# A change to a kernel

A Trainium2 kernel in raw Bass. Each change is traced through the code before it is run; then its result is given, and at the end why.

## The inputs

From the reference program:

~~~python
kernel_name = 'mk_lm_tower_d2_tok_ids256_r4_2a8898'
~~~

The reference program's inputs, by name, type and shape:

~~~text
x: int32 [128, 128]
L0_tok_emb_2: float32 [125000, 64]
L0_tok_emb_3: float32 [125000, 64]
L0_tok_emb_4: float32 [125000, 64]
L0_attn_Wq: float32 [64, 64]
L0_attn_bq: float32 [64]
L0_attn_Wk: float32 [64, 64]
L0_attn_bk: float32 [64]
L0_attn_Wv: float32 [64, 64]
L0_attn_bv: float32 [64]
L0_ffn_route_id: int32 [64]
L0_ffn_Wi: float32 [128, 64]
L0_ffn_bi: float32 [128]
L0_ffn_Wr: float32 [2, 16, 128, 128]
L0_ffn_br: float32 [2, 16, 128]
L0_ffn_Ws: float32 [2, 1, 128, 128]
L0_ffn_bs: float32 [2, 1, 128]
L0_ffn_Wo: float32 [64, 128]
L0_ffn_bo: float32 [64]
L1_attn_w_qkv: float32 [64, 192]
L1_attn_b_qkv: float32 [192]
L1_attn_norm_g: float32 [64]
L1_attn_norm_b: float32 [64]
L1_attn_w_fc1: float32 [64, 192]
L1_attn_b_fc1: float32 [192]
L1_attn_w_fc2: float32 [192, 64]
L1_attn_b_fc2: float32 [64]
L1_ffn_Wq_pk: float32 [64, 512]
L1_ffn_pk_keys: float32 [2, 64, 8, 32]
L1_ffn_Wq: float32 [64, 512]
L1_ffn_keys_table: float32 [32768, 64]
L1_ffn_values_table: float32 [32768, 64]
L1_ffn_Wo: float32 [512, 64]
~~~

## The kernel

This version passes the check below. Parts that the changes do not touch are left out, as marked.

~~~python
import numpy as np
import concourse.bass as bass
from concourse import mybir
from contextlib import ExitStack
ACT = mybir.ActivationFunctionType
ALU = mybir.AluOpType
# ... lines 7 to 12 stand in the diff
PRIME, VOCAB = 31, 125000
HID, EXPERTS, GROUP = 128, 16, 2
ROUTES = SEQS // GROUP
EXPERT_ROW = 2 * HID + 2
HEAD_DIM = 16
MLP, MLP_HALF = 192, 96
HEADS, KEYS, KEY_DIM, TOP = 8, 64, 32, 16
EPS = 1e-5
MASKED = -1e30
REPLACED = -3.0e38
STAIRS = [(0, 1, 16), (1, 1, 8), (2, 1, 5), (3, 1, 4), (4, 1, 3), (5, 3, 2), (8, 8, 1)]
PAIRS = sum(n * m for _, n, m in STAIRS)
# ... lines 25 to 30 stand in the diff
    c = np.zeros((128, C_COLS), np.float32)
    c[:, C_ID:C_ID + 128] = np.eye(128)
    c[:, C_CAUSAL:C_CAUSAL + 128] = np.triu(np.full((128, 128), MASKED), 1)
    head = np.arange(DIM) // HEAD_DIM
    c[:DIM, C_BLOCK:C_BLOCK + DIM] = np.where(head[:, None] == head[None, :], 0.0, MASKED)
    c[:, C_IOTA:C_IOTA + PAIRS] = np.arange(PAIRS)
    for n, g in enumerate(GRAMS):
        c[g - 1:, C_GRAM + n] = 1.0 / (len(GRAMS) + 1)
# ... lines 39 to 46 stand in the diff
            return ctx.enter_context(nc.sbuf_tensor(name, shape, dt))
        def pb(name):
            return ctx.enter_context(nc.psum_tensor(name, [128, 512], F32))
        def sem(name):
            return ctx.enter_context(nc.semaphore(name))
        expert_table = nc.dram_tensor("expert_table", ((EXPERTS + 1) * 128, EXPERT_ROW), F32).ap()
        C = sb("C", [128, C_COLS])
        ident = C[:, C_ID:C_ID + 128]
        causal = C[:, C_CAUSAL:C_CAUSAL + 128]
# ... lines 56 to 68 left out
        keys_sb = sb("keys_sb", [128, 4, 4, KEYS])
        wq_sb = sb("wq_sb", [DIM, HEADS * DIM])
        wo_sb = sb("wo_sb", [DIM, HEADS, DIM])
# ... lines 72 to 76 left out
        quot = sb("quot", [SEQS, 3, TOK])
        index_all = sb("index_all", [TOK, SEQS + 3, INDEX_COLS], I32)
# ... lines 79 to 89 stand in the diff
        stats = sb("stats", [TOK, 6])
# ... lines 91 to 106 left out
        probs = sb("probs", [TOK, TOK])
        rowsum = sb("rowsum", [TOK, 1])
        rsum = sb("rsum", [TOK, 1])
        probsT = sb("probsT", [TOK, TOK])
# ... lines 111 to 114 left out
        mixn = sb("mixn", [DIM, DIM])
        mixT = sb("mixT", [DIM, DIM])
        geluT = sb("geluT", [MLP_HALF, 2, TOK])
        qpkT = sb("qpkT", [128, 4, TOK])
        sims = sb("sims", [TOK, 2 * HEADS, KEYS])
        top = sb("top", [TOK, 2, 2, TOP])
        pos = sb("pos", [TOK, 2, TOP], U32)
        rest = sb("rest", [TOK, 2, KEYS])
        pairs = sb("pairs", [TOK, 2, PAIRS])
        pairs_rest = sb("pairs_rest", [TOK, PAIRS])
        best = sb("best", [TOK, TOP])
        best_pos = sb("best_pos", [TOK, TOP], U32)
        onehot = sb("onehot", [TOK, TOP, PAIRS])
        negbest = sb("negbest", [TOK, 1])
# ... lines 129 to 137 stand in the diff
        h3_cur = sb("h3_cur", [TOK, DIM])
        x4T_cur = sb("x4T_cur", [DIM, TOK])
        x4T = xnT[0:DIM, :]
        qhT = sb("qhT", [DIM, TOK])
        kvT = sb("kvT", [2 * DIM, TOK])
        v_rows = sb("v_rows", [TOK, DIM])
        b_max = sb("b_max", [TOK, 1])
        b_neg = sb("b_neg", [TOK, 1])
        b_probs = sb("b_probs", [TOK, TOK])
        b_sum = sb("b_sum", [TOK, 1])
        b_rsum = sb("b_rsum", [TOK, 1])
# ... lines 149 to 161 stand in the diff
        const_loaded = sem("const_loaded")
        consts_set = sem("consts_set")
        keys_cleared = sem("keys_cleared")
        hashed = sem("hashed")
        hashT_ready = sem("hashT_ready")
        experts_ready = sem("experts_ready")
        experts_stored = sem("experts_stored")
# ... lines 169 to 177 left out
        pT_ps_ready, pT_ready, attn_ps_ready = sem("pT_ps_ready"), sem("pT_ready"), sem("attn_ps_ready")
        hid_ps_ready, hid_ready, ffn_ps_ready = sem("hid_ps_ready"), sem("hid_ready"), sem("ffn_ps_ready")
        qkv1_ps_ready, qkv1_ready = sem("qkv1_ps_ready"), sem("qkv1_ready")
        mix_ps_ready, mixmax_ready, mix_ready = sem("mix_ps_ready"), sem("mixmax_ready"), sem("mix_ready")
        mixn_ready, mixT_ps_ready, mixT_ready = sem("mixn_ready"), sem("mixT_ps_ready"), sem("mixT_ready")
        xf_ps_ready = sem("xf_ps_ready")
        fc1_ps_ready, gelu_ready, mlp_ps_ready = sem("fc1_ps_ready"), sem("gelu_ready"), sem("mlp_ps_ready")
        qpk_ps_ready, qpk_ready = sem("qpk_ps_ready"), sem("qpk_ready")
# ... lines 186 to 198 stand in the diff
            if not isinstance(count, int):
                eng.sem_inc(held, 1)
# ... lines 201 to 207 left out
        def _(sp):
# ... lines 209 to 218 stand in the diff
                    q = h % 4
# ... lines 220 to 226 stand in the diff
            with sp.Fori(0, SEQS) as s:
                store(s)
            sp.wait_ge(out_stored, 16 * SEQS)
            sp.wait_ge(experts_stored, 16)
        @block.gpsimd
        def _(pool):
# ... lines 233 to 235 left out
            def token_rows(s, first=False):
# ... lines 237 to 240 left out
                for n, table in enumerate((emb2, emb3, emb4)):
# ... lines 242 to 267 stand in the diff
                return nc.scalar.activation(dst, src, ACT.Copy)
            def layer_std(s, n):
                wait(act, var_ready, s * LAYER_NORMS + n + 1)
                nc.scalar.activation(std[:, :], mv[:, 1:2], ACT.Sqrt, bias=eps).then_inc(std_ready, 1)
# ... lines 272 to 274 left out
            def front(s, step):
# ... lines 276 to 279 left out
                elif step == 2:
                    wait(act, qkv_ps_ready, s + 1)
                    copy(qkT[:, :, :], front_b[0:DIM, 0:2 * TOK].rearrange("p (a t) -> p a t", a=2))
                    copy(v0[:, :], front_b[:, 256:256 + DIM]).then_inc(qkv_ready, 1)
                elif step == 4:
                    wait(act, negmax_ready, s + 1)
                    nc.scalar.activation(probs[:, :], front_a[:, 128:256], ACT.Exp, bias=negmax[:, :],
# ... lines 287 to 293 stand in the diff
                    transposed(s, 1)
                elif step in (9, 10, 11):
                    n = step - 9
                    wait(act, hid_ps_ready, 3 * s + n + 1)
                    bias = {} if n == 0 else {"bias": expert_w[:, 2 * HID + n - 1:2 * HID + n]}
# ... lines 299 to 303 left out
                elif step == 15:
                    wait(act, qkv1_ps_ready, s + 1)
                    copy(kv1[:, :], front_b[:, 0:128])
                    copy(q1T[:, :], front_b[0:DIM, 128:256]).then_inc(qkv1_ready, 1)
                elif step == 17:
                    wait(act, mixmax_ready, s + 1)
                    nc.scalar.activation(mix[:, :], front_a[0:DIM, 128:128 + DIM], ACT.Exp, bias=negmax[0:DIM, :],
# ... lines 311 to 317 stand in the diff
                    wait(act, xnT_ps_ready, s * LAYER_NORMS + 4)
# ... lines 319 to 327 left out
                    transposed(s, 4)
# ... lines 329 to 392 stand in the diff
            def moments(src):
                dve.drain()
                v.bn_stats(stats[:, :], src)
                dve.drain()
# ... lines 397 to 402 left out
            def negated_max(scores, high, low, scale):
                v.reduce_max(high, scores, AX.X)
                dve.drain()
                return v.tensor_scalar(low, high, -scale, None, ALU.mult)
            def front(s, step):
# ... lines 408 to 451 left out
                elif step == 24:
                    wait(dve, mlp_ps_ready, s + 1)
                    v.tensor_tensor(mlp_sum[:, :], x3[:, :], front_b[:, 384:384 + DIM], ALU.add)
                    dve.drain()
                    v.tensor_tensor(h3[:, :], h2[:, :], mlp_sum[:, :], ALU.add)
# ... lines 457 to 467 stand in the diff
                    dve.drain()
                    for a in range(2):
# ... lines 470 to 476 stand in the diff
                        v.max(top[:, a, 0, 8:16], rest[:, a, :])
                    dve.drain()
                    for a in range(2):
# ... lines 480 to 503 stand in the diff
                    v.tensor_tensor(onehot[:, :, :], best_pos[:, :].unsqueeze(2).broadcast_to([TOK, TOP, PAIRS]),
                                    iota.unsqueeze(1).broadcast_to([TOK, TOP, PAIRS]), ALU.is_equal)
                    dve.drain()
                    v.tensor_tensor(onehot[:, :, :], onehot[:, :, :], pairs[:, 1, :].unsqueeze(1).broadcast_to([TOK, TOP, PAIRS]), ALU.mult)
                elif step == 3:
                    dve.drain()
                    with nc.allow_low_precision(reason="one row number and zeros: exact"):
                        v.tensor_reduce(row_index[:, h, :], onehot[:, :, :], AX.X, ALU.add).then_inc(index_ready, 1)
                    wait(dve, expbest_ready, n + 1)
# ... lines 513 to 523 stand in the diff
                    dve.drain()
                    v.tensor_scalar(b_norm[:, :], b_probs[:, :], b_rsum[:, :], None, ALU.mult).then_inc(b_norm_ready, 1)
# ... lines 526 to 537 stand in the diff
                    v.tensor_copy(x4T_cur[:, :], x4T_next[:, :]).then_inc(carried, 1)
                    dve.drain()
# ... lines 540 to 596 left out
            dve.drain().then_inc(experts_ready, 1)
            for step in range(FRONT_STEPS):
# ... lines 599 to 634 stand in the diff
            def transpose_norm(s, n, src):
                wait(pe, xn_ready, s * LAYER_NORMS + n + 1)
                nc.tensor.transpose(front_a[0:DIM, 0:TOK], src, ident).then_inc(xnT_ps_ready, 1)
            def front(s, step):
# ... lines 639 to 642 left out
                elif step == 2:
# ... lines 644 to 646 left out
                    mm(front_b[:, 256:256 + DIM], xnT[:, :], attn_w_sb[:, 2, :], start=True, stop=True).then_inc(qkv_ps_ready, 1)
                elif step == 3:
                    wait(pe, qkv_ready, s + 1)
# ... lines 650 to 656 stand in the diff
                elif step == 8:
# ... lines 658 to 672 left out
                elif step == 15:
                    wait(pe, xnT_ready, s * LAYER_NORMS + 3)
                    mm(front_b[:, 0:128], xnT[:, :], qkv_sb[:, DIM:3 * DIM], start=True, stop=True)
                    mm(front_b[0:DIM, 128:256], qkv_sb[:, 0:DIM], xnT[:, :], start=True, stop=True).then_inc(qkv1_ps_ready, 1)
                elif step == 16:
                    wait(pe, qkv1_ready, s + 1)
                    mm(front_a[0:DIM, 128:128 + DIM], kv1[:, 0:DIM], kv1[:, DIM:2 * DIM], start=True, stop=False)
# ... lines 680 to 686 stand in the diff
                elif step == 21:
# ... lines 688 to 699 left out
                elif step == 26:
                    wait(pe, xnT_ready, s * LAYER_NORMS + 5)
# ... lines 702 to 751 stand in the diff
                last = nc.tensor.transpose(front_a[:, 128 * n:128 * n + 128], hashes[:, n, :], ident)
# ... lines 753 to 776 stand in the diff
    a = {k: np.ascontiguousarray(v) for k, v in inputs.items()}
    def aug(w, b):
        return np.concatenate([w, b[None, :]], axis=0)
    arrays = {
# ... lines 781 to 790 left out
        "fc2": a["L1_attn_w_fc2"].reshape(2, MLP_HALF, DIM).transpose(1, 0, 2), "bfc2": a["L1_attn_b_fc2"][None, :],
# ... lines 792 to 798 stand in the diff
    args = [nc.dram_tensor(k, v.shape, mybir.dt.from_np(v.dtype), kind="ExternalInput").ap() for k, v in arrays.items()]
# ... lines 800 to 803 left out
~~~

## The check

Each version is built for the chip and then run in the instruction-level simulator with its race detector on. The run must end, and the outputs must be finite and agree with the reference within bounds. A version can fail by a data race, a semaphore race, a deadlock, NaN or inf, wrong values, a read of memory that it has not written, or a refusal by the build. The simulator fills memory that was never written with NaN and refuses most reads of bytes that still belong to an earlier tile. The race detector takes semaphore waits and drains, with what follows from them, as order. Queue order serves between TensorE's matmuls and transposes, except in the row-tile case below; on another engine it does not order a compute instruction's write after an earlier compute instruction's read, whatever the distance. It also counts as data races, when nothing orders them, two engines on one PSUM bank and 32-partition quadrant, reads included; two matmuls from different row tiles of one tiling mode into one bank and quadrant; and two Pool instructions in which different Q7 cores both read or both write the same 16 partitions, the cores being counted from each operand's start partition. A wait on an engine's compute instruction covers its earlier compute instructions. Most reads of SBUF or PSUM bytes last written under another tensor's name are refused, padding included.

## Change 1, to the kernel above

~~~diff
--- before.py
+++ after.py
@@ -7,6 +7,7 @@
 AX = mybir.AxisListType
 F32 = mybir.dt.float32
 I32 = mybir.dt.int32
+BF16 = mybir.dt.bfloat16
 U32 = mybir.dt.uint32
 SEQS, TOK, DIM = 128, 128, 64
 GRAMS = (2, 3, 4)
@@ -25,6 +26,17 @@
 STEPS = 4
 FRONT_STEPS = HEADS * STEPS
 INDEX_COLS = 4
+GATHERED = 6
+DENSE = HEADS - GATHERED
+SLOTS = KEYS * KEYS // 128
+GROUP_SLOTS = 2
+GROUP_COLS = GROUP_SLOTS * TOK
+GROUPS = SLOTS // GROUP_SLOTS
+NOT_RANKED = 64
+HEAD_A, HEAD_B = GATHERED, GATHERED + 1
+UNITS = [HEAD_B, 0, 1, 2, 3, HEAD_A, 4, 5]
+SUMS_AT = {0: 0, 1: 1, 2: 2, 3: 3, 4: 4, 6: 5}
+DIAGONALS_AT = {0: 1, 1: 2, 2: 3, 3: 4, 5: 5, 7: 0}
 C_ID, C_CAUSAL, C_BLOCK, C_IOTA, C_GRAM, C_PART, C_EPS = 0, 128, 256, 320, 320 + PAIRS, 323 + PAIRS, 324 + PAIRS
 C_COLS = 325 + PAIRS
 def constants():
@@ -39,8 +51,16 @@
     c[:, C_PART] = np.arange(128)
     c[:, C_EPS] = EPS
     return c
+def selections():
+    pair = np.arange(KEYS * KEYS)
+    m = np.zeros((2 * KEYS, KEYS * KEYS), np.float32)
+    m[pair % KEYS, pair] = 1.0
+    m[KEYS + pair // KEYS, pair] = 1.0
+    return m
+def key_numbers():
+    return np.tile(np.repeat(np.arange(KEYS, dtype=np.float32), TOP), (128, 1))
 def tower(nc, x, emb2, emb3, emb4, attn_w, wi_aug, route, wr, br, ws, bs, wo_ffn, bo, qkv_aug, norm_gb,
-          fc1_aug, fc2, bfc2, wq_pk, pk_keys, wq, kv_table, wo, const, out):
+          fc1_aug, fc2, bfc2, wq_pk, pk_keys, wq, kv_table, wo, const, sel, key_no, out):
     ctx = ExitStack()
     with ctx:
         def sb(name, shape, dt=F32):
@@ -79,11 +99,13 @@
         route_i = sb("route_i", [128, ROUTES], I32)
         route_f = sb("route_f", [128, ROUTES])
         route_ok = sb("route_ok", [128, ROUTES])
-        wr_sb = sb("wr_sb", [HID, 2, EXPERTS, HID])
+        rows = sb("rows", [TOK, GATHERED, TOP, 2 * DIM])
+        space = rows[:, :, :, :].rearrange("p h k d -> p (h k d)")
+        wr_sb = space[:, 0:2 * EXPERTS * HID].rearrange("p (l e c) -> p l e c", l=2, e=EXPERTS)
+        experts = space[:, 2 * EXPERTS * HID:2 * EXPERTS * HID + (EXPERTS + 1) * EXPERT_ROW].rearrange("p (e c) -> p e c", e=EXPERTS + 1)
         br_sb = sb("br_sb", [HID, 2, EXPERTS])
         ws_sb = sb("ws_sb", [HID, 2, HID])
         bs_sb = sb("bs_sb", [HID, 2])
-        experts = sb("experts", [HID, EXPERTS + 1, EXPERT_ROW])
         index_cur = sb("index_cur", [TOK, INDEX_COLS], I32)
         emb = sb("emb", [TOK, 3, DIM])
         expert_w = sb("expert_w", [HID, EXPERT_ROW])
@@ -129,9 +151,25 @@
         expbest = sb("expbest", [TOK, TOP])
         expsum = sb("expsum", [TOK, 1])
         rexp = sb("rexp", [TOK, 1])
-        weight = sb("weight", [TOK, HEADS, TOP])
-        row_index = sb("row_index", [TOK, HEADS, TOP], I32)
-        rows = sb("rows", [TOK, HEADS, TOP, 2 * DIM])
+        weight = sb("weight", [TOK, GATHERED, TOP])
+        row_index = sb("row_index", [TOK, GATHERED, TOP], I32)
+        table = sb("table", [128, DENSE, SLOTS, 2 * DIM])
+        sel_sb = sb("sel_sb", [2 * KEYS, SLOTS, 128])
+        sel_bf = sb("sel_bf", [2 * KEYS, SLOTS, 128], BF16)
+        key_no_f = sb("key_no_f", [TOK, KEYS, TOP])
+        key_no_bf = sb("key_no_bf", [TOK, KEYS, TOP], BF16)
+        pos_bf = sb("pos_bf", [TOK, 2, TOP], BF16)
+        rank_code = sb("rank_code", [TOK, 2, TOP], BF16)
+        selected = sb("selected", [TOK, PAIRS])
+        key_hot = sb("key_hot", [TOK, 2, KEYS, TOP], BF16)
+        key_code = sb("key_code", [TOK, 2, KEYS])
+        lnsum = sb("lnsum", [TOK, 1])
+        shift = sb("shift", [TOK, 1])
+        key_score = sb("key_score", [TOK, 2, KEYS])
+        scoreT = sb("scoreT", [2 * KEYS, DENSE, TOK])
+        codeT = sb("codeT", [2 * KEYS, DENSE, TOK], BF16)
+        pair_exp = sb("pair_exp", [128, 2, GROUP_COLS])
+        pair_weight = sb("pair_weight", [128, 2, GROUP_COLS])
         diag = sb("diag", [TOK, 2, TOP, TOK])
         h3_next = sb("h3_next", [TOK, DIM])
         x4T_next = sb("x4T_next", [DIM, TOK])
@@ -149,13 +187,16 @@
         b_norm = sb("b_norm", [TOK, TOK])
         b_probsT = sb("b_probsT", [TOK, TOK])
         headT = sb("headT", [DIM, TOK])
+        y_sum = sb("y_sum", [TOK, DIM])
         out_sb = sb("out_sb", [TOK, DIM])
         front_a, front_b = pb("front_a"), pb("front_b")
-        sim_ps = [pb("sim_ps0"), pb("sim_ps1")]
+        sim_ps = pb("sim_ps")
         kv_ps = pb("kv_ps")
-        score_ps = pb("score_ps")
+        dense_ps = pb("dense_ps")
         turn_ps = pb("turn_ps")
-        y_ps = pb("y_ps")
+        pair_ps = [pb("pair_ps0"), pb("pair_ps1")]
+        score_ps = turn_ps[:, 128:256]
+        y_ps = turn_ps[:, 64:128]
         loaded = sem("loaded")
         ids_loaded = sem("ids_loaded")
         experts_loaded = sem("experts_loaded")
@@ -186,13 +227,17 @@
         sim_ps_ready, sims_ready = sem("sim_ps_ready"), sem("sims_ready")
         best_ready, expbest_ready = sem("best_ready"), sem("expbest_ready")
         weight_ready, index_ready = sem("weight_ready"), sem("index_ready")
-        rows_loaded = [sem(f"rows_loaded{h}") for h in range(HEADS)]
+        rows_loaded = [sem(f"rows_loaded{h}") for h in range(GATHERED)]
         diag_ready, kv_done, qhT_ready = sem("diag_ready"), sem("kv_done"), sem("qhT_ready")
-        kvT_ready, b_scores_ready, v_ready = sem("kvT_ready"), sem("b_scores_ready"), sem("v_ready")
+        kvT_ready, v_ready, v_copied, y_added = sem("kvT_ready"), sem("v_ready"), sem("v_copied"), sem("y_added")
         b_neg_ready, b_probs_ready, b_norm_ready = sem("b_neg_ready"), sem("b_probs_ready"), sem("b_norm_ready")
         b_pT_ps_ready, b_pT_ready = sem("b_pT_ps_ready"), sem("b_pT_ready")
-        headT_ps_ready, headT_ready, y_ready = sem("headT_ps_ready"), sem("headT_ready"), sem("y_ready")
+        headT_ps_ready, headT_ready = sem("headT_ps_ready"), sem("headT_ready")
         q_ps_ready, sims_used, x4T_used = sem("q_ps_ready"), sem("sims_used"), sem("x4T_used")
+        score_code_ready, code_ps_ready, codeT_ready = sem("score_code_ready"), sem("code_ps_ready"), sem("codeT_ready")
+        pair_ps_ready, pair_exp_ready, pair_weight_ready = sem("pair_ps_ready"), sem("pair_exp_ready"), sem("pair_weight_ready")
+        dense_done, dense_set = [sem("dense_done_a"), sem("dense_done_b")], sem("dense_set")
+        tables_loaded, y_ps_ready = sem("tables_loaded"), sem("y_ps_ready")
         carried, out_ready, out_stored = sem("carried"), sem("out_ready"), sem("out_stored")
         def wait(eng, semaphore, count):
             eng.wait_ge(semaphore, count)
@@ -209,10 +254,15 @@
             sp.dma_start(C[:, :], const).then_inc(const_loaded, 16)
             sp.dma_start(ids[:, :], x).then_inc(ids_loaded, 16)
             sp.dma_start(route_i[:, :], route.partition_broadcast(128)).then_inc(ids_loaded, 16)
-            for dst, src in ((wr_sb, wr), (br_sb, br), (ws_sb, ws), (bs_sb, bs)):
-                sp.dma_start(dst[:], src).then_inc(experts_loaded, 16)
+            for dst, src in ((wr_sb, wr), (br_sb[:], br), (ws_sb[:], ws), (bs_sb[:], bs)):
+                sp.dma_start(dst, src).then_inc(experts_loaded, 16)
             for dst, src in SMALL_LOADS:
                 sp.dma_start(dst[:], src).then_inc(loaded, 16)
+            sp.dma_start(key_no_f[:, :, :], key_no.rearrange("p (k r) -> p k r", k=KEYS)).then_inc(tables_loaded, 16)
+            sp.dma_start(sel_sb[:, :, :], sel.rearrange("k (c p) -> k c p", p=128)).then_inc(tables_loaded, 16)
+            for d in range(DENSE):
+                head_table = kv_table[(GATHERED + d) * KEYS * KEYS:(GATHERED + d + 1) * KEYS * KEYS, :]
+                sp.dma_start(table[:, d, :, :], head_table.rearrange("(c p) d -> p c d", p=128)).then_inc(tables_loaded, 16)
             sp.wait_ge(keys_cleared, 1)
             for half in range(2):
                 for h in range(HEADS):
@@ -220,7 +270,7 @@
                     sp.dma_start(keys_sb[q * KEY_DIM:(q + 1) * KEY_DIM, half * 2 + h // 4, q, :],
                                  pk_keys[half, h, :, :]).then_inc(loaded, 16)
             sp.wait_ge(experts_ready, 1)
-            sp.dma_start(expert_table.rearrange("(e p) c -> p e c", p=128), experts[:]).then_inc(experts_stored, 16)
+            sp.dma_start(expert_table.rearrange("(e p) c -> p e c", p=128), experts).then_inc(experts_stored, 16)
             def store(s):
                 wait(sp, out_ready, s + 1)
                 sp.dma_start(out[bass.ds(s, 1), :, :].rearrange("a t d -> t (a d)"), out_sb[:, :]).then_inc(out_stored, 16)
@@ -242,26 +292,37 @@
                     gather(emb[:, n, :], table, index_cur[:, n:n + 1]).then_inc(emb_loaded, 16)
                 gather(expert_w[:, :], expert_table, index_cur[:, 3:4]).then_inc(expert_arrived, 16)
             def head_rows(s, h):
-                wait(pool, index_ready, s * HEADS + h + 1)
+                wait(pool, index_ready, s * GATHERED + h + 1)
                 for k in range(TOP):
                     gather(rows[:, h, k, :], kv_table, row_index[:, h, k:k + 1]).then_inc(rows_loaded[h], 16)
             pool.wait_ge(experts_stored, 16)
             token_rows(0, first=True)
             token_rows(1)
-            for h in range(HEADS):
+            for h in range(GATHERED):
                 head_rows(0, h)
             token_rows(2)
             with pool.Fori(0, SEQS - 2) as i:
-                for h in range(HEADS):
-                    wait(pool, kv_done, i * HEADS + h + 1)
+                for h in range(GATHERED):
+                    wait(pool, kv_done, i * GATHERED + h + 1)
                     head_rows(i + 1, h)
-                    if h == HEADS // 2 - 1:
+                    if h == GATHERED // 2 - 1:
                         token_rows(i + 3)
-            for h in range(HEADS):
-                wait(pool, kv_done, (SEQS - 2) * HEADS + h + 1)
+            for h in range(GATHERED):
+                wait(pool, kv_done, (SEQS - 2) * GATHERED + h + 1)
                 head_rows(SEQS - 1, h)
             pool.wait_ge(emb_loaded, 48 * (SEQS + 1))
             pool.wait_ge(expert_arrived, 16 * (SEQS + 1))
+        def dense_head(s, t):
+            return (0, s, t) if t < GROUPS else (1, s + 1, t - GROUPS)
+        def group_count(s, t):
+            return s * 2 * GROUPS + t + GROUPS + 1
+        class Kv:
+            def __init__(self, s, h):
+                if h < GATHERED:
+                    self.ps, self.done, self.count = kv_ps[:, 128 * (h % 2):128 * (h % 2) + TOK], kv_done, s * GATHERED + h + 1
+                else:
+                    d = h - GATHERED
+                    self.ps, self.done, self.count = dense_ps[:, 128 * d:128 * d + TOK], dense_done[d], s + 1
         @block.scalar
         def _(act):
             def copy(dst, src):
@@ -287,7 +348,7 @@
                                          scale=DIM ** -0.5, accum_out=rowsum[:, :]).then_inc(probs_ready, 1)
                 elif step == 5:
                     wait(act, pT_ps_ready, s + 1)
-                    copy(probsT[:, :], front_a[:, 256:384]).then_inc(pT_ready, 1)
+                    copy(probsT[:, :], front_a[:, 0:TOK]).then_inc(pT_ready, 1)
                 elif step == 7:
                     layer_std(s, 1)
                 elif step == 8:
@@ -311,7 +372,7 @@
                                          scale=HEAD_DIM ** -0.5, accum_out=rowsum[0:DIM, :]).then_inc(mix_ready, 1)
                 elif step == 18:
                     wait(act, mixT_ps_ready, s + 1)
-                    copy(mixT[:, :], front_a[0:DIM, 256:256 + DIM]).then_inc(mixT_ready, 1)
+                    copy(mixT[:, :], front_a[0:DIM, 0:DIM]).then_inc(mixT_ready, 1)
                 elif step == 20:
                     layer_std(s, 3)
                 elif step == 21:
@@ -329,64 +390,84 @@
                 elif step == 26:
                     wait(act, qpk_ps_ready, s + 1)
                     copy(qpkT[:, :, :], front_b[:, :].rearrange("p (a t) -> p a t", a=4)).then_inc(qpk_ready, 1)
-                elif step == 30:
-                    if not isinstance(s, int) or s > 0:
+                elif step in (29, 31):
+                    b = (step - 29) // 2
+                    if b == 0 and (not isinstance(s, int) or s > 0):
                         wait(act, sims_used, s)
-                    for b in range(2):
-                        wait(act, sim_ps_ready, 2 * s + b + 1)
-                        copy(sims[:, 8 * b:8 * b + 8, :], sim_ps[b][:, :].rearrange("p (a t) -> p a t", a=8)).then_inc(sims_ready, 1)
-            def select(s, h, step):
+                    wait(act, sim_ps_ready, 2 * s + b + 1)
+                    copy(sims[:, 8 * b:8 * b + 8, :], sim_ps[:, :].rearrange("p (a t) -> p a t", a=8)).then_inc(sims_ready, 1)
+            def select(s, u, step):
+                h = UNITS[u]
                 if step == 1:
-                    wait(act, best_ready, s * HEADS + h + 1)
-                    nc.scalar.activation(expbest[:, :], best[:, :], ACT.Exp, bias=negbest[:, :],
-                                         accum_out=expsum[:, :]).then_inc(expbest_ready, 1)
+                    wait(act, best_ready, s * HEADS + u + 1)
+                    last = nc.scalar.activation(expbest[:, :], best[:, :], ACT.Exp, bias=negbest[:, :],
+                                                accum_out=expsum[:, :])
+                    if h >= GATHERED:
+                        act.drain()
+                        last = nc.scalar.activation(lnsum[:, :], expsum[:, :], ACT.Ln)
+                    last.then_inc(expbest_ready, 1)
+                elif step == 3 and h >= GATHERED:
+                    wait(act, code_ps_ready, s * DENSE + (h == HEAD_A) + 1)
+                    copy(scoreT[:, h - GATHERED, :], sim_ps[:, 0:TOK])
+                    copy(codeT[:, h - GATHERED, :], sim_ps[:, TOK:2 * TOK]).then_inc(codeT_ready, 1)
+            def dense(s, t):
+                wait(act, pair_ps_ready, group_count(s, t))
+                nc.scalar.activation(pair_exp[:, t % 2, :], pair_ps[t % 2][:, 0:GROUP_COLS], ACT.Exp).then_inc(pair_exp_ready, 1)
             def diagonals(s, h, step, steps=STEPS):
                 if step == 0:
-                    wait(act, weight_ready, s * HEADS + h + 1)
+                    wait(act, weight_ready, s * GATHERED + h + 1)
                 for k in range(TOP // steps * step, TOP // steps * (step + 1)):
                     last = nc.scalar.activation(diag[:, h % 2, k, :], ident, ACT.Copy, scale=weight[:, h, k:k + 1])
                 if step == steps - 1:
                     last.then_inc(diag_ready, 1)
-            def back(s, h, step, last_seq=False):
-                n = s * HEADS + h
+            def back(s, u, step, last_seq=False):
+                n = s * HEADS + u
+                kv = Kv(s, UNITS[u])
                 if step == 0:
-                    wait(act, kv_done, n + 1)
-                    copy(kvT[:, :], kv_ps[:, 128 * (h % 2):128 * (h % 2) + TOK])
+                    wait(act, kv.done, kv.count)
                     wait(act, q_ps_ready, n + 1)
+                    copy(kvT[:, :], kv.ps)
                     copy(qhT[:, :], turn_ps[0:DIM, 384:512]).then_inc(kvT_ready, 1)
                 elif step == 1:
                     wait(act, v_ready, n + 1)
-                    copy(v_rows[:, :], turn_ps[:, 0:DIM])
+                    copy(v_rows[:, :], turn_ps[:, 0:DIM]).then_inc(v_copied, 1)
                     wait(act, b_neg_ready, n + 1)
-                    nc.scalar.activation(b_probs[:, :], score_ps[:, 0:TOK], ACT.Exp, bias=b_neg[:, :],
+                    nc.scalar.activation(b_probs[:, :], score_ps, ACT.Exp, bias=b_neg[:, :],
                                          scale=DIM ** -0.5, accum_out=b_sum[:, :]).then_inc(b_probs_ready, 1)
-                if h + 2 < HEADS:
-                    diagonals(s, h + 2, step)
-                elif not last_seq:
-                    diagonals(s + 1, h + 2 - HEADS, step)
+                if u in DIAGONALS_AT:
+                    h = DIAGONALS_AT[u]
+                    if h > 0:
+                        diagonals(s, h, step)
+                    elif not last_seq:
+                        diagonals(s + 1, h, step)
             act.wait_ge(const_loaded, 16)
             act.wait_ge(loaded, N_LOADED)
             for step in range(FRONT_STEPS):
                 front(0, step)
-            for h in range(HEADS):
+            for u in range(HEADS):
                 for step in range(STEPS):
-                    front(1, h * STEPS + step)
-                    select(0, h, step)
-            for h in range(2):
-                diagonals(0, h, 0, steps=1)
+                    front(1, u * STEPS + step)
+                    select(0, u, step)
+            diagonals(0, 0, 0, steps=1)
+            for t in range(GROUPS, 2 * GROUPS):
+                dense(-1, t)
             with act.Fori(0, SEQS - 2) as i:
-                for h in range(HEADS):
+                for u in range(HEADS):
                     for step in range(STEPS):
-                        front(i + 2, h * STEPS + step)
-                        select(i + 1, h, step)
-                        back(i, h, step)
-            for h in range(HEADS):
+                        front(i + 2, u * STEPS + step)
+                        dense(i, u * STEPS + step)
+                        select(i + 1, u, step)
+                        back(i, u, step)
+            for u in range(HEADS):
                 for step in range(STEPS):
-                    select(SEQS - 1, h, step)
-                    back(SEQS - 2, h, step)
-            for h in range(HEADS):
+                    dense(SEQS - 2, u * STEPS + step)
+                    select(SEQS - 1, u, step)
+                    back(SEQS - 2, u, step)
+            for u in range(HEADS):
                 for step in range(STEPS):
-                    back(SEQS - 1, h, step, last_seq=True)
+                    if u * STEPS + step < GROUPS:
+                        dense(SEQS - 1, u * STEPS + step)
+                    back(SEQS - 1, u, step, last_seq=True)
         @block.vector
         def _(dve):
             v = nc.vector
@@ -457,11 +538,16 @@
                     moments(h3[:, :])
                 elif step == 25:
                     normalize(s, 4, h3[:, :], xn[:, :])
-            def select(s, h, step):
-                n = s * HEADS + h
+            def dense(s, t):
+                wait(dve, pair_exp_ready, group_count(s, t))
+                v.scalar_tensor_tensor(pair_weight[:, t % 2, :], pair_ps[t % 2][:, GROUP_COLS:2 * GROUP_COLS],
+                                       float(-NOT_RANKED), pair_exp[:, t % 2, :], ALU.is_lt, ALU.mult).then_inc(pair_weight_ready, 1)
+            def select(s, u, step):
+                n = s * HEADS + u
+                h = UNITS[u]
                 part = [sims[:, h, :], sims[:, HEADS + h, :]]
                 if step == 0:
-                    if h == 0:
+                    if u == 0:
                         wait(dve, sims_ready, 2 * s + 2)
                     for a in range(2):
                         v.max(top[:, a, 0, 0:8], part[a])
@@ -470,7 +556,7 @@
                         v.max_index(pos[:, a, 0:8], top[:, a, 0, 0:8], part[a])
                     for a in range(2):
                         last = v.match_replace(rest[:, a, :], top[:, a, 0, 0:8], part[a], REPLACED)
-                    if h == HEADS - 1:
+                    if u == HEADS - 1:
                         last.then_inc(sims_used, 1)
                     dve.drain()
                     for a in range(2):
@@ -480,24 +566,35 @@
                         v.max_index(pos[:, a, 8:16], top[:, a, 0, 8:16], rest[:, a, :])
                 elif step == 1:
                     dve.drain()
-                    v.tensor_scalar(top[:, 0, 1, :], pos[:, 0, :], float(h * KEYS * KEYS), None, ALU.add)
-                    v.tensor_scalar(top[:, 1, 1, :], pos[:, 1, :], float(KEYS), None, ALU.mult)
-                    dve.drain()
+                    sums = 1
+                    if h < GATHERED:
+                        sums = 2
+                        v.tensor_scalar(top[:, 0, 1, :], pos[:, 0, :], float(h * KEYS * KEYS), None, ALU.add)
+                        v.tensor_scalar(top[:, 1, 1, :], pos[:, 1, :], float(KEYS), None, ALU.mult)
+                        dve.drain()
+                    else:
+                        v.tensor_copy(pos_bf[:, :, :], pos[:, :, :])
                     at = 0
                     for i0, ni, nj in STAIRS:
-                        v.tensor_tensor(pairs[:, :, at:at + ni * nj].rearrange("p a (i j) -> p a i j", i=ni),
-                                        top[:, 0, :, i0:i0 + ni].unsqueeze(3).broadcast_to([TOK, 2, ni, nj]),
-                                        top[:, 1, :, 0:nj].unsqueeze(2).broadcast_to([TOK, 2, ni, nj]), ALU.add)
+                        v.tensor_tensor(pairs[:, 0:sums, at:at + ni * nj].rearrange("p a (i j) -> p a i j", i=ni),
+                                        top[:, 0, 0:sums, i0:i0 + ni].unsqueeze(3).broadcast_to([TOK, sums, ni, nj]),
+                                        top[:, 1, 0:sums, 0:nj].unsqueeze(2).broadcast_to([TOK, sums, ni, nj]), ALU.add)
                         at += ni * nj
                     dve.drain()
                     v.max(best[:, 0:8], pairs[:, 0, :])
                     dve.drain()
                     v.tensor_scalar(negbest[:, :], best[:, 0:1], -1.0, None, ALU.mult)
-                    v.max_index(best_pos[:, 0:8], best[:, 0:8], pairs[:, 0, :])
+                    if h < GATHERED:
+                        v.max_index(best_pos[:, 0:8], best[:, 0:8], pairs[:, 0, :])
                     v.match_replace(pairs_rest[:, :], best[:, 0:8], pairs[:, 0, :], REPLACED)
                     dve.drain()
                     v.max(best[:, 8:16], pairs_rest[:, :]).then_inc(best_ready, 1)
-                elif step == 2:
+                elif h < GATHERED:
+                    select_rows(s, h, n, step)
+                else:
+                    select_codes(s, h, n, step)
+            def select_rows(s, h, n, step):
+                if step == 2:
                     dve.drain()
                     v.max_index(best_pos[:, 8:16], best[:, 8:16], pairs_rest[:, :])
                     dve.drain()
@@ -513,11 +610,45 @@
                     v.reciprocal(rexp[:, :], expsum[:, :])
                     dve.drain()
                     v.tensor_scalar(weight[:, h, :], expbest[:, :], rexp[:, :], None, ALU.mult).then_inc(weight_ready, 1)
-            def back(s, h, step):
-                n = s * HEADS + h
+            def select_codes(s, h, n, step):
+                if step == 2:
+                    dve.drain()
+                    v.match_replace(pairs[:, 0, :], best[:, 8:16], pairs_rest[:, :], REPLACED)
+                    dve.drain()
+                    v.tensor_scalar(selected[:, :], pairs[:, 0, :], REPLACED, -1.0, ALU.is_equal, ALU.mult)
+                    dve.drain()
+                    at = 0
+                    for i0, ni, nj in STAIRS:
+                        with nc.allow_low_precision(reason="counts up to 16: exact"):
+                            v.tensor_reduce(rank_code[:, 0, i0:i0 + ni], selected[:, at:at + ni * nj].rearrange("p (i j) -> p i j", i=ni),
+                                            AX.X, ALU.add)
+                        at += ni * nj
+                    v.tensor_tensor(key_hot[:, :, :, :], pos_bf[:, :, :].unsqueeze(2).broadcast_to([TOK, 2, KEYS, TOP]),
+                                    key_no_bf[:, :, :].unsqueeze(1).broadcast_to([TOK, 2, KEYS, TOP]), ALU.is_equal)
+                    dve.drain()
+                    v.tensor_tensor(key_hot[:, :, :, :], key_hot[:, :, :, :],
+                                    rank_code[:, :, :].unsqueeze(2).broadcast_to([TOK, 2, KEYS, TOP]), ALU.mult)
+                elif step == 3:
+                    dve.drain()
+                    v.tensor_reduce(key_code[:, :, :], key_hot[:, :, :, :], AX.X, ALU.add)
+                    wait(dve, expbest_ready, n + 1)
+                    v.tensor_tensor(shift[:, :], negbest[:, :], lnsum[:, :], ALU.subtract)
+                    dve.drain()
+                    v.tensor_scalar(key_score[:, 0, :], sims[:, h, :], shift[:, :], None, ALU.add)
+                    v.tensor_copy(key_score[:, 1, :], sims[:, HEADS + h, :])
+                    dve.drain().then_inc(score_code_ready, 1)
+            def add_head(s, u):
+                wait(dve, y_ps_ready, s * HEADS + u + 1)
+                if u == HEADS - 1:
+                    dve.drain()
+                    v.tensor_tensor(out_sb[:, :], y_sum[:, :], y_ps, ALU.add).then_inc(out_ready, 1)
+                else:
+                    v.tensor_tensor(y_sum[:, :], h3_cur[:, :] if u == 0 else y_sum[:, :], y_ps, ALU.add).then_inc(y_added, 1)
+            def back(s, u, step):
+                n = s * HEADS + u
                 if step == 1:
-                    wait(dve, b_scores_ready, n + 1)
-                    negated_max(score_ps[:, 0:TOK], b_max[:, :], b_neg[:, :], DIM ** -0.5).then_inc(b_neg_ready, 1)
+                    wait(dve, v_copied, n + 1)
+                    negated_max(score_ps, b_max[:, :], b_neg[:, :], DIM ** -0.5).then_inc(b_neg_ready, 1)
                 elif step == 2:
                     wait(dve, b_probs_ready, n + 1)
                     v.reciprocal(b_rsum[:, :], b_sum[:, :])
@@ -526,12 +657,10 @@
                 elif step == 3:
                     wait(dve, b_pT_ps_ready, n + 1)
                     v.tensor_copy(b_probsT[:, :], turn_ps[:, 128:256]).then_inc(b_pT_ready, 1)
-            def back_end(s, h):
-                wait(dve, headT_ps_ready, s * HEADS + h + 1)
+            def back_end(s, u):
+                wait(dve, headT_ps_ready, s * HEADS + u + 1)
                 v.tensor_copy(headT[:, :], turn_ps[0:DIM, 256:384]).then_inc(headT_ready, 1)
-            def finish(s):
-                wait(dve, y_ready, s + 1)
-                v.tensor_tensor(out_sb[:, :], h3_cur[:, :], y_ps[:, 0:DIM], ALU.add).then_inc(out_ready, 1)
+                add_head(s, u)
             def carry(first=False):
                 if not first:
                     v.tensor_copy(h3_cur[:, :], h3_next[:, :])
@@ -599,36 +728,45 @@
                 front(0, step)
             dve.wait_ge(qpk_ps_ready, 1)
             carry(first=True)
-            for h in range(HEADS):
+            dve.wait_ge(tables_loaded, 16 * (2 + DENSE))
+            v.tensor_copy(key_no_bf[:], key_no_f[:])
+            v.tensor_copy(sel_bf[:], sel_sb[:])
+            for r in range(TOP):
+                v.memset(rank_code[:, 1, r:r + 1], float(r - NOT_RANKED))
+            dve.drain().then_inc(dense_set, 1)
+            for u in range(HEADS):
                 for step in range(STEPS):
-                    front(1, h * STEPS + step)
-                    select(0, h, step)
+                    front(1, u * STEPS + step)
+                    select(0, u, step)
             dve.wait_ge(qpk_ps_ready, 2)
             carry()
+            for t in range(GROUPS, 2 * GROUPS):
+                dense(-1, t)
             with dve.Fori(0, SEQS - 2) as i:
-                for h in range(HEADS):
+                for u in range(HEADS):
                     for step in range(STEPS):
-                        front(i + 2, h * STEPS + step)
-                        back(i, h, step)
-                        select(i + 1, h, step)
-                    back_end(i, h)
-                finish(i)
+                        front(i + 2, u * STEPS + step)
+                        back(i, u, step)
+                        select(i + 1, u, step)
+                        dense(i, u * STEPS + step)
+                    back_end(i, u)
                 wait(dve, qpk_ps_ready, i + 3)
                 wait(dve, out_stored, 16 * i + 16)
                 carry()
-            for h in range(HEADS):
+            for u in range(HEADS):
                 for step in range(STEPS):
-                    back(SEQS - 2, h, step)
-                    select(SEQS - 1, h, step)
-                back_end(SEQS - 2, h)
-            finish(SEQS - 2)
+                    back(SEQS - 2, u, step)
+                    select(SEQS - 1, u, step)
+                    dense(SEQS - 2, u * STEPS + step)
+                back_end(SEQS - 2, u)
             dve.wait_ge(out_stored, 16 * (SEQS - 1))
             carry()
-            for h in range(HEADS):
+            for u in range(HEADS):
                 for step in range(STEPS):
-                    back(SEQS - 1, h, step)
-                back_end(SEQS - 1, h)
-            finish(SEQS - 1)
+                    back(SEQS - 1, u, step)
+                    if u * STEPS + step < GROUPS:
+                        dense(SEQS - 1, u * STEPS + step)
+                back_end(SEQS - 1, u)
         @block.tensor
         def _(pe):
             mm = nc.tensor.matmul
@@ -650,7 +788,7 @@
                     mm(front_a[:, 128:256], qkT[:, 0, :], qkT[:, 1, :], start=True, stop=True).then_inc(scores_ready, 1)
                 elif step == 5:
                     wait(pe, probs_ready, s + 1)
-                    nc.tensor.transpose(front_a[:, 256:384], probs[:, :], ident).then_inc(pT_ps_ready, 1)
+                    nc.tensor.transpose(front_a[:, 0:TOK], probs[:, :], ident).then_inc(pT_ps_ready, 1)
                 elif step == 6:
                     wait(pe, pT_ready, s + 1)
                     mm(front_b[:, 384:384 + DIM], probsT[:, :], v0[:, :], start=True, stop=True).then_inc(attn_ps_ready, 1)
@@ -680,7 +818,7 @@
                     mm(front_a[0:DIM, 128:128 + DIM], ident[0:DIM, 0:DIM], block_mask, start=False, stop=True).then_inc(mix_ps_ready, 1)
                 elif step == 18:
                     wait(pe, mixn_ready, s + 1)
-                    nc.tensor.transpose(front_a[0:DIM, 256:256 + DIM], mixn[:, :], ident[0:DIM, 0:DIM]).then_inc(mixT_ps_ready, 1)
+                    nc.tensor.transpose(front_a[0:DIM, 0:DIM], mixn[:, :], ident[0:DIM, 0:DIM]).then_inc(mixT_ps_ready, 1)
                 elif step == 19:
                     wait(pe, mixT_ready, s + 1)
                     mm(front_a[:, 384:384 + DIM], q1T[:, :], mixT[:, :], start=True, stop=True).then_inc(xf_ps_ready, 1)
@@ -702,50 +840,82 @@
                     for c in range(4):
                         last = mm(front_b[:, 128 * c:128 * c + 128], wq_pk_sb[:, 128 * c:128 * c + 128], xnT[0:DIM, :], start=True, stop=True)
                     last.then_inc(qpk_ps_ready, 1)
-                elif step == 27:
-                    wait(pe, qpk_ready, s + 1)
-                    for b in range(2):
-                        for c in range(2):
-                            last = mm(sim_ps[b][:, 256 * c:256 * c + 256], qpkT[:, 2 * b + c, :],
-                                      keys_sb[:, 2 * b + c, :, :].rearrange("p a k -> p (a k)"), start=True, stop=True)
-                        last.then_inc(sim_ps_ready, 1)
+                elif step in (27, 30):
+                    b = (step - 27) // 3
+                    if b == 0:
+                        wait(pe, qpk_ready, s + 1)
+                        if not isinstance(s, int) or s > 0:
+                            wait(pe, codeT_ready, s * DENSE)
+                    else:
+                        wait(pe, sims_ready, 2 * s + 1)
+                    for c in range(2):
+                        last = mm(sim_ps[:, 256 * c:256 * c + 256], qpkT[:, 2 * b + c, :],
+                                  keys_sb[:, 2 * b + c, :, :].rearrange("p a k -> p (a k)"), start=True, stop=True)
+                    last.then_inc(sim_ps_ready, 1)
+            def select(s, u, step):
+                h = UNITS[u]
+                if step == 3 and h >= GATHERED:
+                    wait(pe, score_code_ready, s * DENSE + (h == HEAD_A) + 1)
+                    nc.tensor.transpose(sim_ps[:, 0:TOK], key_score[:, :, :].rearrange("p a k -> p (a k)"), ident)
+                    nc.tensor.transpose(sim_ps[:, TOK:2 * TOK], key_code[:, :, :].rearrange("p a k -> p (a k)"), ident).then_inc(code_ps_ready, 1)
+            def dense_pairs(s, t):
+                d, seq, g = dense_head(s, t)
+                if g == 0:
+                    wait(pe, codeT_ready, seq * DENSE + (d == 0) + 1)
+                for c in range(GROUP_SLOTS):
+                    mm(pair_ps[t % 2][:, c * TOK:(c + 1) * TOK], sel_sb[:, g * GROUP_SLOTS + c, :], scoreT[:, d, :],
+                       start=True, stop=True)
+                for c in range(GROUP_SLOTS):
+                    last = mm(pair_ps[t % 2][:, GROUP_COLS + c * TOK:GROUP_COLS + (c + 1) * TOK], sel_bf[:, g * GROUP_SLOTS + c, :],
+                              codeT[:, d, :], start=True, stop=True)
+                last.then_inc(pair_ps_ready, 1)
+            def dense_sum(s, t):
+                d, seq, g = dense_head(s, t)
+                wait(pe, pair_weight_ready, group_count(s, t))
+                for c in range(GROUP_SLOTS):
+                    last = mm(dense_ps[:, 128 * d:128 * d + TOK], table[:, d, g * GROUP_SLOTS + c, :],
+                              pair_weight[:, t % 2, c * TOK:(c + 1) * TOK],
+                              start=(g == 0 and c == 0), stop=(g == GROUPS - 1 and c == GROUP_SLOTS - 1))
+                if g == GROUPS - 1:
+                    last.then_inc(dense_done[d], 1)
+            def dense_sum_before(s, t):
+                if t > 0:
+                    dense_sum(s, t - 1)
+                else:
+                    dense_sum(s - 1, 2 * GROUPS - 1)
             def weighted_sum(s, h, first, count):
-                n = s * HEADS + h
                 if first == 0:
-                    wait(pe, diag_ready, n + 1)
+                    wait(pe, diag_ready, s * GATHERED + h + 1)
                     wait(pe, rows_loaded[h], 16 * TOP * s + 16 * TOP)
                 for k in range(first, first + count):
                     last = mm(kv_ps[:, 128 * (h % 2):128 * (h % 2) + TOK], rows[:, h, k, :], diag[:, h % 2, k, :],
                               start=(k == 0), stop=(k == TOP - 1))
                 if first + count == TOP:
                     last.then_inc(kv_done, 1)
-            def back(s, h, step, last_seq=False):
-                n = s * HEADS + h
+            def back(s, u, step):
+                n = s * HEADS + u
+                h = UNITS[u]
                 if step == 0:
-                    if h == 0:
+                    if u == 0:
                         wait(pe, carried, s + 1)
+                    else:
+                        wait(pe, y_added, s * (HEADS - 1) + u)
                     mm(turn_ps[0:DIM, 384:512], wq_sb[:, h * DIM:(h + 1) * DIM], x4T_cur[:, :], start=True, stop=True).then_inc(q_ps_ready, 1)
                     wait(pe, kvT_ready, n + 1)
-                    nc.tensor.transpose(turn_ps[:, 0:DIM], kvT[DIM:2 * DIM, :], ident[DIM:2 * DIM, DIM:2 * DIM]).then_inc(v_ready, 1)
-                    mm(score_ps[:, 0:TOK], qhT[:, :], kvT[0:DIM, :], start=True, stop=False)
-                    mm(score_ps[:, 0:TOK], ident, causal, start=False, stop=True).then_inc(b_scores_ready, 1)
+                    nc.tensor.transpose(turn_ps[:, 0:DIM], kvT[DIM:2 * DIM, :], ident[DIM:2 * DIM, DIM:2 * DIM])
+                    mm(score_ps, qhT[:, :], kvT[0:DIM, :], start=True, stop=False)
+                    mm(score_ps, ident, causal, start=False, stop=True).then_inc(v_ready, 1)
                 elif step == 2:
                     wait(pe, b_norm_ready, n + 1)
                     nc.tensor.transpose(turn_ps[:, 128:256], b_norm[:, :], ident).then_inc(b_pT_ps_ready, 1)
                 elif step == 3:
                     wait(pe, b_pT_ready, n + 1)
                     mm(turn_ps[0:DIM, 256:384], v_rows[:, :], b_probsT[:, :], start=True, stop=True).then_inc(headT_ps_ready, 1)
-                if step in (1, 2):
-                    half = (step - 1) * TOP // 2
-                    if h + 1 < HEADS:
-                        weighted_sum(s, h + 1, half, TOP // 2)
-                    elif not last_seq:
-                        weighted_sum(s + 1, 0, half, TOP // 2)
-            def back_end(s, h):
-                wait(pe, headT_ready, s * HEADS + h + 1)
-                last = mm(y_ps[:, 0:DIM], headT[:, :], wo_sb[:, h, :], start=(h == 0), stop=(h == HEADS - 1))
-                if h == HEADS - 1:
-                    last.then_inc(y_ready, 1)
+                if step in (1, 2) and u in SUMS_AT:
+                    weighted_sum(s, SUMS_AT[u], (step - 1) * TOP // 2, TOP // 2)
+            def back_end(s, u):
+                wait(pe, headT_ready, s * HEADS + u + 1)
+                mm(y_ps, headT[:, :], wo_sb[:, UNITS[u], :], start=True, stop=True).then_inc(y_ps_ready, 1)
             pe.wait_ge(const_loaded, 16)
             pe.wait_ge(hashed, 1)
             for n in range(3):
@@ -753,24 +923,51 @@
             last.then_inc(hashT_ready, 1)
             pe.wait_ge(loaded, N_LOADED)
             pe.wait_ge(consts_set, 1)
-            for s in range(2):
-                for step in range(FRONT_STEPS):
-                    front(s, step)
-            weighted_sum(0, 0, 0, TOP)
+            for step in range(FRONT_STEPS):
+                front(0, step)
+            for u in range(HEADS):
+                for step in range(STEPS):
+                    front(1, u * STEPS + step)
+                    select(0, u, step)
+            pe.wait_ge(dense_set, 1)
+            pe.wait_ge(tables_loaded, 16 * (2 + DENSE))
+            for t in range(GROUPS, 2 * GROUPS):
+                dense_pairs(-1, t)
+                if t > GROUPS:
+                    dense_sum_before(-1, t)
             with pe.Fori(0, SEQS - 2) as i:
-                for h in range(HEADS):
+                for u in range(HEADS):
                     for step in range(STEPS):
-                        front(i + 2, h * STEPS + step)
-                        back(i, h, step)
-                    back_end(i, h)
-            for h in range(HEADS):
+                        front(i + 2, u * STEPS + step)
+                        dense_pairs(i, u * STEPS + step)
+                        if u == step == 0:
+                            dense_sum_before(i, 0)
+                        back(i, u, step)
+                        select(i + 1, u, step)
+                        if u + step > 0:
+                            dense_sum_before(i, u * STEPS + step)
+                    back_end(i, u)
+            for u in range(HEADS):
                 for step in range(STEPS):
-                    back(SEQS - 2, h, step)
-                back_end(SEQS - 2, h)
-            for h in range(HEADS):
+                    dense_pairs(SEQS - 2, u * STEPS + step)
+                    if u == step == 0:
+                        dense_sum_before(SEQS - 2, 0)
+                    back(SEQS - 2, u, step)
+                    select(SEQS - 1, u, step)
+                    if u + step > 0:
+                        dense_sum_before(SEQS - 2, u * STEPS + step)
+                back_end(SEQS - 2, u)
+            for u in range(HEADS):
                 for step in range(STEPS):
-                    back(SEQS - 1, h, step, last_seq=True)
-                back_end(SEQS - 1, h)
+                    t = u * STEPS + step
+                    if t < GROUPS:
+                        dense_pairs(SEQS - 1, t)
+                    if t == 0:
+                        dense_sum_before(SEQS - 1, 0)
+                    back(SEQS - 1, u, step)
+                    if 0 < t <= GROUPS:
+                        dense_sum_before(SEQS - 1, t)
+                back_end(SEQS - 1, u)
 def kernel(**inputs):
     import concourse.bacc as _bacc
     from concourse.bass_utils import run_bass_kernel_spmd as _run
@@ -792,7 +989,7 @@
         "wq_pk": a["L1_ffn_Wq_pk"], "pk_keys": a["L1_ffn_pk_keys"].transpose(0, 2, 3, 1), "wq": a["L1_ffn_Wq"],
         "kv_table": np.concatenate([a["L1_ffn_keys_table"], a["L1_ffn_values_table"]], axis=1),
         "wo": a["L1_ffn_Wo"].reshape(HEADS, DIM, DIM).transpose(1, 0, 2),
-        "const": constants(),
+        "const": constants(), "sel": selections(), "key_no": key_numbers(),
     }
     arrays = {f"in_{k}": np.ascontiguousarray(v) for k, v in arrays.items()}
     nc = _bacc.Bacc("TRN2", target_bir_lowering=False, num_devices=1)
~~~

### Trace

1. Hunks in order.
   - The dtype, constant and input hunks add BF16, the unit order `UNITS = [HEAD_B, 0, 1, 2, 3, HEAD_A, 4, 5]`, and the inputs `sel` and `key_no`.
   - `wr_sb` and `experts` become views of `rows`, which shrinks to 6 heads. `weight` and `row_index` shrink too. `table`, `sel_sb`, `scoreT`, `codeT`, `pair_exp`, `pair_weight` and others are new.
   - PSUM: one `sim_ps`, plus `kv_ps`, `dense_ps`, `turn_ps` and two `pair_ps`. `score_ps` and `y_ps` become columns 128:256 and 64:128 of `turn_ps`.
   - Semaphores: `b_scores_ready` and `y_ready` go; `v_copied`, `y_added`, `y_ps_ready`, `codeT_ready` and the pair counts come.
   - SP loads the tables. Pool gathers 6 heads.
   - ACT, DVE and PE get unit order, `dense`, `select_codes`, `add_head`, `dense_pairs` and `dense_sum`.
   - The front's pT and mixT move to columns starting at 0 of `front_a`. Similarity work splits over PE steps 27 and 30 and ACT steps 29 and 31.

2. Space of the aliased views. `wr_sb` takes 2·16·128 = 4096 elements and `experts` 17·258 = 4386, together 8482, against 6·16·128·2·64/64, that is 6·16·128 = 12288 per partition. They fit. Gathers into `rows` start after `pool.wait_ge(experts_stored, 16)`, and the views keep the name `rows`. PSUM has front_a, front_b, sim, kv, dense, turn and two pair tensors: 8 banks. For SBUF, the growth is about 24 KiB net and the whole total cannot be formed from the printed lines.

3. Do the counts of `sim_ps` hold? PE `front(s)` step 27 waits `codeT_ready, s * DENSE`. In loop trip i, s = i+2 asks for 2i+4, which is both dense heads of sequences 0 to i+1. Head A of i+1 is selected at u=5, step 3, t=23, ahead of t=27. Step 30 waits `sims_ready` 2s+1, given by ACT at step 29. ACT's step 29 waits `sims_used` = s, given by DVE at t=28. The next transposes into the bank follow `score_code_ready`, and DVE has by then waited for `sims_ready` 2s+2, so the step 31 copy is over. No cycle appears.

4. Pair counts. `group_count(-1, 16)` = -32+16+17 = 1, and `group_count(0, 0)` = 17, following 16 prologue groups. At t, `pair_ps[t % 2]` is rewritten after `dense_sum(t-2)`, which waited for DVE's pair weight of t-2; that one followed ACT's exp. `pair_exp` and `pair_weight` inherit the same chain. A middle trip, t=16: pairs for d=1, seq i+1, group 0 wait `codeT_ready` 2(i+1)+1, set at t=3. The last sum of d=0, t=15, runs at t=16 and is needed at u=5, t=20. In the last sequence `0 < t <= GROUPS` covers t=16, so it finishes too.

5. Can ACT's read of `dense_ps` meet a PE write? At t=0 the final sum of d=1 is issued before `back(i, 0, 0)`, which waits `kvT_ready`, so ACT has read before the next sum. At t=20 only pairs are issued before `back`. The two halves of the bank are also never open as accumulation groups together. With ACT's wait on `q_ps_ready` ahead of its copy, that closes it. `kv_ps` is likewise written in steps 1 and 2, after the step 0 wait.

6. Are the codes right? A first key holds minus its count c and a second key holds r-64; the comparison r-64-c < -64 holds exactly for r < c. An unchosen key gives 0, so the sum is at least -64. The values are small integers, exact in BF16. `rank_code` reduction sits under `allow_low_precision`, and `key_code` is F32. `lnsum` is read after `expbest_ready`, with a drain between the accumulator output and Ln.

7. The shared `turn_ps` bank across engines. For one unit: PE writes q at 384:512; ACT copies it and increments `kvT_ready`; PE writes v and the scores, then `v_ready`; ACT copies v, `v_copied`; DVE takes the maximum, `b_neg_ready`; ACT exponentiates; DVE gives `b_norm_ready`; PE transposes; DVE copies; PE writes headT; DVE copies; PE writes y; DVE adds, `y_added`. PE's next q waits `y_added` s·7+u, for u=1 of s=0 the value 1; seven increments come per sequence. At u=0 `carried` stands in. No two different engines meet on the bank.

8. What of TensorE against itself on that bank? In `back` step 0, after `kvT_ready`, the lines are:
   `nc.tensor.transpose(turn_ps[:, 0:DIM], kvT[DIM:2 * DIM, :], ident[DIM:2 * DIM, DIM:2 * DIM])`
   `mm(score_ps, qhT[:, :], kvT[0:DIM, :], start=True, stop=False)`
   The transpose's operands start at partition 64 with K=64, so it runs in row tile 64 to 127. `qhT` is `[DIM, TOK]` and starts at partition 0 with K=64, so the score matmul runs in row tile 0 to 63. Both outputs cover 128 partitions. It is one tiling mode with two row tiles.

9. Is the bank the same? `score_ps = turn_ps[:, 128:256]` now, and v goes to `turn_ps[:, 0:64]`. Both are in one 2 KiB bank, in all four quadrants. Before the change `score_ps` was its own `pb` tensor, so the same pair of instructions wrote two banks.

10. Does something order the pair? The transpose lost its `.then_inc(v_ready, 1)`, and no wait stands between the lines. Queue order is the only candidate. The Trainium skill's PSUM page says two TensorE writes from different row tiles of one tiling mode into one bank and quadrant raise `PSUM_COLLISION`, and that ordering them is software's job. The check names the same case. Disjoint columns do not help, since the rule goes by bank and quadrant. The third matmul (`ident`, `causal`, K=128) is of another mode and adds nothing.

11. Other row-tile pairs, briefly. The q matmul uses row 0 with K=64, and the preceding y matmul is also row 0, with `y_added` between. The similarity, pair and dense sums use K=128. The moved front transposes into `front_a` columns 0 follow waits on `probs_ready` and `mixn_ready`; further front lines are left out.

12. Weighing. The counts of the new pipeline close, and the arithmetic holds. The unordered pair in step 8 is met at the first `back(0, 0, 0)` in the first loop trip and recurs for every unit, on every schedule. Nothing printed in the prologue fails before it; the SBUF total stays unproved. The forecast is a data race on the `turn_ps` bank between the v transpose and the score matmul.

Verdict before the run: it fails with a data race (chance of passing: 5 in 100).

### Result

The version failed with a data race.

~~~text
PsumBankConflict: PSUM bank conflict (core 0): PE WRITE(turn_ps) and the earlier PE WRITE(turn_ps) both use PSUM bank 5, partitions 0-31, and nothing orders them: the earlier instruction is PE instruction #179 and engine PE is only synchronized with PE instructions through #178. PSUM collision: two Tensor Engine matmuls from different row tiles (stationary operands at SBUF partitions 64 and 0, tiling mode 64x128) write the same PSUM bank quadrant (partitions 0-127 and 0-127) without ordering. The PE array runs different row tiles of one tiling mode concurrently; on trn2 this is NRT error 1004 (PSUM_COLLISION) at 4 or more fp32 columns per matmul and silently wrong sums at 1-2 columns.
Prior Instruction I-4800 :  PE Matmult out=[dt.float32@turn_ps_set:[[512, 128], [1, 64]]] in=[dt.float32@C_set+24064:[[375, 64], [1, 64]], dt.float32@kvT_set+8192:[[128, 64], [1, 128]]] start_tensor_calc=True stop_tensor_calc=True is_transpose=True tile_size=(64, 128) tile_position=(64, 0) 
Current Instruction I-4801 :  PE Matmult out=[dt.float32@turn_ps_set+128:[[512, 128], [1, 128]]] in=[dt.float32@kvT_set:[[128, 64], [1, 128]], dt.float32@qhT_set:[[128, 64], [1, 128]]] start_tensor_calc=True stop_tensor_calc=False tile_size=(64, 128) tile_position=(0, 0) 
~~~

## Trying a fix

Step 8 found the pair: PE instruction #179 is the K=64 v transpose at row 64, and `score_ps` at row 0 follows unordered in bank 5. A K=128 matmul of all `kvT` with identity columns 64:128 gives v outside that tiling mode. A second fault hides behind: DVE `back` step 1 awaits `v_copied`, ACT's `select` awaits `best_ready`.

~~~diff
--- before.py
+++ after.py
@@ -429,7 +429,7 @@
                     copy(kvT[:, :], kv.ps)
                     copy(qhT[:, :], turn_ps[0:DIM, 384:512]).then_inc(kvT_ready, 1)
-                elif step == 1:
                     wait(act, v_ready, n + 1)
                     copy(v_rows[:, :], turn_ps[:, 0:DIM]).then_inc(v_copied, 1)
+                elif step == 1:
                     wait(act, b_neg_ready, n + 1)
                     nc.scalar.activation(b_probs[:, :], score_ps, ACT.Exp, bias=b_neg[:, :],
@@ -903,5 +903,5 @@
                     mm(turn_ps[0:DIM, 384:512], wq_sb[:, h * DIM:(h + 1) * DIM], x4T_cur[:, :], start=True, stop=True).then_inc(q_ps_ready, 1)
                     wait(pe, kvT_ready, n + 1)
-                    nc.tensor.transpose(turn_ps[:, 0:DIM], kvT[DIM:2 * DIM, :], ident[DIM:2 * DIM, DIM:2 * DIM])
+                    mm(turn_ps[:, 0:DIM], kvT[:, :], ident[:, DIM:2 * DIM], start=True, stop=True)
                     mm(score_ps, qhT[:, :], kvT[0:DIM, :], start=True, stop=False)
                     mm(score_ps, ident, causal, start=False, stop=True).then_inc(v_ready, 1)
~~~

The v and score writes no longer form two row tiles of one mode; `kv1` followed by the K=64 mask matmul already mixes modes this way in one bank. ACT now copies v in step 0, before its `select` step 1 waits on DVE, so `v_copied` arrives without a cycle. PE gives `v_ready` within its own step 0 after `kvT_ready`, and counts stay n + 1. Remaining risk: later hazards of the dense pipeline and left-out lines. Chance of passing: 77 in 100.

The patched version passed the check.

The run confirms that the full-K v matmul may share the bank with the scores, in the simulator; the patched version was not run on a chip. The patch cures the fault without adding a wait or a drain between the two writes. It gives up an overlap: ACT waits for v and the scores in step 0, ahead of that step's diagonals. The move of the v copy was not run alone, so no run shows that it was needed. By the code, issuing ACT's `back` before `select` is another place to mend.

## Why change 1 failed

The deciding rule is on the Trainium skill's PSUM page: TensorE writes from different row tiles of one tiling mode may not meet in one bank and quadrant at the same time, and software must order them. Before the change `score_ps` was its own `pb` tensor, so another bank protected the same lines.

The second fault, read from the code and not shown by a run, has its own rule: each engine issues its queue in order, so two engines may not each wait for an increment queued behind the other's wait. ACT's `select` step 1 stood ahead of its v copy, and DVE's `back` step 1 ahead of its `select`. Before the change DVE waited there for `b_scores_ready` from PE, which closed no cycle.

A chip would be harmed by the first: the page reports error 1004 at 4 or more fp32 columns, and these writes have 64 and 128.

The trace in hindsight. The forecast was right; steps 8 to 10 decided it.

Step 2 is false in "6·16·128·2·64/64": that is 24576; `rows` has 6·16·2·64 = 12288.

Step 12 is false in "recurs for every unit, on every schedule". By the code a deadlock stops the first unit (not run): DVE awaits `v_copied` while ACT awaits `best_ready`. No step compared these orders. The patched version moves ACT's v copy into step 0, ahead of that `select`.

Step 11 leaned on left-out front lines. The result settles that the build accepted the kernel, closing the SBUF doubt.

To carry over. When PSUM tensors are merged into one bank, compare, per quadrant, the row tile and tiling mode of the TensorE writes there that no wait separates. When a wait moves to another engine's semaphore, compare the issue order of both engines for a cycle.
